# A change to a kernel

A Trainium2 kernel in raw Bass. Each change is traced through the code before it is run; then its result is given, and at the end why.

## The inputs

From the reference program:

~~~python
kernel_name = 'mk_cond_seq_d1_seqx_r4_96e6b1'
~~~

The reference program's inputs, by name, type and shape:

~~~text
x: float32 [8, 512, 256]
cond_1024: float32 [8, 256]
L0_cond_Wc: float32 [256, 1536]
L0_cond_bc: float32 [1536]
L0_cond_Wq: float32 [256, 256]
L0_cond_bq: float32 [256]
L0_cond_Wk: float32 [256, 256]
L0_cond_bk: float32 [256]
L0_cond_Wv: float32 [256, 256]
L0_cond_bv: float32 [256]
L0_cond_Wo: float32 [256, 256]
L0_cond_bo: float32 [256]
L0_cond_W1: float32 [256, 1024]
L0_cond_b1: float32 [1024]
L0_cond_W2: float32 [1024, 256]
L0_cond_b2: float32 [256]
~~~

## The kernel

This version passes the check below. Parts that the changes do not touch are left out, as marked.

~~~python
from contextlib import ExitStack
import concourse.bass as bass
from concourse import mybir
F32 = mybir.dt.float32
F32R = mybir.dt.float32r
BF16 = mybir.dt.bfloat16
ALU = mybir.AluOpType
ACT = mybir.ActivationFunctionType
AXX = mybir.AxisListType.X
NB, S, H = 8, 512, 256
NH, DH = 16, 16
MLP = 4 * H
P = 128
KC = H // P
TT = S // P
JT = MLP // P
NSLOT = 6
STACKED = 2 * NSLOT * 16
PART_SLOTS = (((0, 3, 5), (1, 4), (2,)), ((2, 4, 5), (1, 3), (0,)))
MROW = NSLOT * DH
KROWS = MROW + 2
G = 4
NG = NH // G
STEPS = NG * TT
EPS = 1e-5
ORDER = (0, 2, 1, 3)
QK_BANKS = (4, 5, 2, 3)
DOWN_BANK = 2
MOD_BANKS = (1, 6, 7)
C_BLOCKS = (1, 1) + (3,) * (STEPS - 4) + (4, 3)
TURN_BLOCKS, QK_BLOCKS, V_BLOCKS = (1, 1), (0, 1, 0, 1), (0, 1, 0, 1)
UP_BLOCKS, DOWN_BLOCKS = (1, 1, 1), (2, 2, 2, 2, 2, 0, 0, 0)
EARLY_FIRST, EARLY_TURN, EARLY_MID, EARLY_QK, EARLY_V = 2, (4, 0), 3, (0, 2, 0, 2), (1, 1, 1, 1)
assert sum(map(sum, (C_BLOCKS, TURN_BLOCKS, QK_BLOCKS, V_BLOCKS, UP_BLOCKS, DOWN_BLOCKS))) == NH * TT
HALF, EXTRA = NH * TT // 2, 8
OLD_BLOCKS = (4,) * 6 + (0,) * (STEPS - 6)
NEW_BLOCKS = (0,) * 6 + (4,) * (STEPS - 6)
OLD_TURN = 5
def max_banks(*stretches):
    used, bank_of, back = {}, [], []
    for n, banks in enumerate(banks for banks, blocks in stretches for _ in range(blocks)):
        bank = min(banks, key=lambda b: used.get(b, -1))
        bank_of.append(bank)
        back.append(n - used[bank] if bank in used else 0)
        used[bank] = n
    return tuple(bank_of), tuple(back)
def attention(blocks):
    for s, n in enumerate(blocks):
        alone = n if s < 2 or s % TT == 1 else min(n, 2) if s % TT == 2 else 0
        yield (6, 7), alone
        yield (6, 7, 5 - (s - 1) // TT % 2), n - alone
MAX_FIRST = max_banks(((6, 7, 0, 1), HALF + 2), ((6, 7, 5), EXTRA - 2), *attention(OLD_BLOCKS))
MAX_SECOND = max_banks(*attention(NEW_BLOCKS), ((6, 7, 0, 1), NH * TT - sum(NEW_BLOCKS)))
MAX_STEADY = max_banks(*attention(C_BLOCKS), ((6, 7), NH * TT - sum(C_BLOCKS)))
assert HALF + EXTRA + sum(OLD_BLOCKS) == NH * TT and OLD_TURN < STEPS // 2
IDLE_START, IDLE_ATTENTION = (10, 2, 3, 6), (2, 4)
WO_AT, TURN_AT = 2, 6
LAST_TURN_AT, LAST_UP_AT = 4, 7
LAST_NORM_AT = 5
LAST_UP_BANKS, LAST_LEAD = (6, 7, 0, 1), 4
HB, HR = 2, 3
SH1, SC1, G1, SH2, SC2, G2 = range(6)
def dit_block(nc, x, c, Wc, bc, Wq, bq, Wk, bk, Wv, bv, Wo, bo, W1, b1, W2, b2, out,
              c6_scr, y_scr, r_scr):
    with ExitStack() as ctx:
        def sb(name, shape, dt=F32):
            return ctx.enter_context(nc.sbuf_tensor(name, shape, dt))
        def sem(name):
            return ctx.enter_context(nc.semaphore(name))
        ps = ctx.enter_context(nc.psum_tensor("ps", [P, 8, 512], F32))
        wqkvo = [sb(f"wqkvo_{n}", [P, 4, KC, H], F32R) for n in ("hi", "lo")]
        w1 = [sb(f"w1_{n}", [P, KC, MLP], F32R) for n in ("hi", "lo")]
        w2 = [sb(f"w2_{n}", [P, JT, H], F32R) for n in ("hi", "lo")]
        bo_b = sb("bo_b", [P, H])
        b2_b = sb("b2_b", [P, H])
        bias_t = sb("bias_t", [P, 3 * KC + JT])
# ... lines 77 to 82 left out
        mod = sb("mod", [P, 12, NB])
        xa = sb("xa", [P, TT, H])
        xn = [xa, sb("xn2", [P, TT, H])]
        stats = [sb(f"stats{n}", [P, TT, 6]) for n in (1, 2)]
# ... lines 87 to 122 left out
        xd = sb("xd", [P, TT, H])
        x1 = sb("x1", [P, TT, H])
        hb = z1
        hh = sb("hh", [P, HR, S], F32R)
        hl = sb("hl", [P, HR, S], F32R)
        osb = xn[1]
# ... lines 129 to 143 left out
        stat_done = [sem(f"stat_done{n}") for n in (1, 2)]
        rstd_done = [sem(f"rstd_done{n}") for n in (1, 2)]
        xn_done = [sem(f"xn_done{n}") for n in (1, 2)]
        tp_done = [sem(f"tp_done{n}") for n in (1, 2)]
        z_done = [sem(f"z_done{n}") for n in (1, 2)]
        zh_done = [sem(f"zh_done{n}") for n in (1, 2)]
# ... lines 150 to 176 left out
        yl_done = sem("yl_done")
        wo_done = sem("wo_done")
        gbo_done = sem("gbo_done")
        xg_done = sem("xg_done")
        x1_gated = sem("x1_gated")
        x1_done = sem("x1_done")
        gb2_done = sem("gb2_done")
        x1g_done = sem("x1g_done")
        w1_done = sem("w1_done")
        gelu_done = sem("gelu_done")
        hh_done = sem("hh_done")
        hl_done = sem("hl_done")
        w2_done = sem("w2_done")
        o_gated = sem("o_gated")
        o_done = sem("o_done")
        last_half, last_normed = sem("last_half"), sem("last_normed")
        last_den_loaded = [sem(f"last_den_loaded{k}") for k in range(KC)]
        last_loaded = [sem(f"last_loaded{k}") for k in range(KC)]
        out_written = sem("out_written")
        def schedule(step, engine):
            for i in range(-2, NB + 1):
                step(i, i % 2)
        def runs(i, lag):
            return not isinstance(i, int) or 0 <= i + lag < NB
        def later(i, lag, n):
            return not isinstance(i, int) or i + lag >= n
        def final(b):
            return isinstance(b, int) and b == NB - 1
        def z_of(n, b):
            return rb if n == 1 and final(b) else z[n]
        def zh_of(n, b):
            return zh[0] if final(b) else zh[n]
        def zl_of(n, b):
            return zl[0] if final(b) else zl[n]
        def xn_of(n, b):
            if n == 0 and at(b, 1):
                return x1
            return xd if n == 1 and final(b) else xn[n]
        def x1_of(b):
            return xa if final(b) else x1
        def at(b, n):
            return isinstance(b, int) and b == n
        def turn_blocks(i):
            return EARLY_TURN if early(i) else TURN_BLOCKS
        def qk_blocks(i):
            return QK_BLOCKS if later(i, 0, 1) else EARLY_QK
        def mid_blocks(i):
            return 0 if later(i, 0, 1) else EARLY_MID
        def v_blocks(i):
            return V_BLOCKS if later(i, 0, 1) else EARLY_V
        def max_of(b):
            return MAX_STEADY if later(b, 0, 2) else MAX_SECOND if later(b, 0, 1) else MAX_FIRST
        def c_blocks(i, s):
            return (OLD_BLOCKS[s], NEW_BLOCKS[s]) if isinstance(i, int) and i == 0 else (0, C_BLOCKS[s])
        def tail_blocks(i):
            new = NEW_BLOCKS if isinstance(i, int) and i == 0 else C_BLOCKS
            return NH * TT - mid_blocks(i) - sum(map(sum, (new, TURN_BLOCKS, qk_blocks(i), v_blocks(i))))
        def relieved(n, b):
            return n == 0 and (at(b, 0) or at(b, 1) or at(b, 2)) or n == 1 and final(b)
        def spared(b):
            return at(b, 1) or at(b, 2)
        def up_banks(b):
            return LAST_UP_BANKS if isinstance(b, int) and b >= NB - 2 else (4, 5)
        def early(i):
            return isinstance(i, int) and i < 0
        block = ctx.enter_context(nc.Block())
        @block.sync
        def _(sp):
            sp.dma_start(stage[0:NB, 1, 0:H], c).then_inc(c_loaded, 16)
            sp.dma_start(xa[:], x[0].rearrange("(t p) f -> p t f", p=P)).then_inc(xa_loaded, 16)
            for k in range(KC):
                sp.dma_start(wc_half[k][:, 0:2 * H], Wc[k * P:(k + 1) * P, 0:2 * H]).then_inc(wc_loaded[0], 16)
            sp.dma_start(stage[0:NB, 1, 256:256 + 6 * H], bc.rearrange("(o f) -> o f", o=1).broadcast_to([NB, 6 * H]))\
                .then_inc(bc_loaded, 16)
            def qkvo_weights(n, w, loaded):
                sp.dma_start(stage[:, 0, n * 512:(n + 1) * 512].rearrange("p (c f) -> p c f", c=KC),
                             w.rearrange("(c p) f -> p c f", p=P)).then_inc(loaded, 16)
# ... lines 254 to 256 left out
            for b, rows in ((bq, KC), (bk, KC), (bv, KC), (b1, JT)):
                sp.dma_start(stage[row:row + rows, 1, 1792:1920], b.rearrange("(c p) -> c p", p=P)).then_inc(bias_loaded, 16)
                row += rows
            sp.dma_start(x1[:], x[1].rearrange("(t p) f -> p t f", p=P)).then_inc(xb_loaded, 16)
# ... lines 261 to 270 left out
            def modulation_rows():
                sp.wait_ge(c6_added, 2)
                sp.dma_start(c6_scr[:], stage[0:NB, 1, 256:256 + 6 * H]).then_inc(c6_written, 16)
            def step(i, par):
                if runs(i, 2) and not early(i):
                    b = i + 2
                    sp.wait_ge(tp_done[0], b)
                    sp.dma_start(xa[:], x[bass.ds(b, 1)].rearrange("o (t p) f -> p (o t) f", p=P)).then_inc(xa_loaded, 16)
                if runs(i, 0):
                    if later(i, 0, 1):
                        sp.wait_ge(x1_done, i)
                    sp.dma_start(xd[:], x[bass.ds(i, 1)].rearrange("o (t p) f -> p (o t) f", p=P)).then_inc(xd_loaded, 16)
                    sp.dma_start(ga[:], c6_scr[bass.ds(i, 1), G1 * H:(G1 + 1) * H].broadcast_to([P, H])).then_inc(ga_loaded, 16)
                if runs(i, -1):
# ... lines 285 to 287 left out
                def load_maxima(stack, first, last, loaded):
                    for n in range(2):
                        sp.dma_start(stack[MROW + n:MROW + n + 1, first:last, :], mrow[0:last - first, n, :]).then_inc(loaded, 16)
# ... lines 291 to 293 left out
                def last_outputs():
                    for g in range(NG):
# ... lines 296 to 306 left out
                        sp.wait_ge(r_written, 16 * (i + k) + 16)
                        sp.dma_start(last_rb[:, k, :], r_scr[8 * k:8 * k + 8].unsqueeze(1).broadcast_to([8, DH, S])).then_inc(last_loaded[k], 16)
                if final(i):
                    last_outputs()
                elif runs(i, 0):
# ... lines 312 to 316 left out
                    sp.dma_start(den, y_scr[:, DH, :].rearrange("h (a s) -> h a s", s=NH * S // P)).then_inc(den_loaded, 16)
                    sp.wait_ge(xg_done, i + 1)
                    for k in range(KC):
                        sp.dma_start(yc[:, k, :], y_scr[8 * k:8 * k + 8, 0:DH, :]).then_inc(yc_loaded, 16)
                def fill_stack(b, n, which=(0, 1, 2)):
                    j = ORDER[n]
                    w, m = divmod(j, KC)
                    stack = (qst, kst)[w][par]
                    for part in which:
                        sp.wait_ge((part_h, part_m, part_l)[part], 4 * b + n + 1)
                        for slot in PART_SLOTS[w][part]:
                            sp.dma_start(stack[slot:MROW:NSLOT, 8 * m:8 * m + 8, :], parts[:, j, part, :]).then_inc(stack_loaded[m], 16)
# ... lines 329 to 350 left out
                if runs(i, 2) and not (early(i) and later(i, 2, 1)):
                    fill_stack(i + 2, 2, (0,))
                if runs(i, 0) and not final(i):
                    sp.wait_ge(r_written, 16 * i + 16)
                    for k in range(KC):
                        sp.dma_start(rb[:, k, :], r_scr[8 * k:8 * k + 8].unsqueeze(1).broadcast_to([8, DH, S])).then_inc(rb_loaded, 16)
                if runs(i, 2) and not (early(i) and later(i, 2, 1)):
                    fill_stack(i + 2, 2, (1, 2))
                    fill_stack(i + 2, 3)
                if early(i) and not later(i, 2, 1):
                    modulation_rows()
                if runs(i, 1) and not early(i):
                    sp.wait_ge(mrow_done, 2 * i + 4)
                    load_maxima(qst[1 - par], 0, NH, m_loaded)
                if final(i - 1):
                    for n in range(2):
                        rows = out[i - 1].rearrange("(t p) f -> p t f", p=P)
                        sp.wait_ge(o_done, i + n)
                        sp.dma_start(rows[:, 2 * n:2 * n + 2, :], osb[:, 2 * n:2 * n + 2, :]).then_inc(out_written, 16)
                elif runs(i, -1):
                    sp.wait_ge(o_done, i)
                    sp.dma_start(out[bass.ds(i - 1, 1)].rearrange("o (t p) f -> p (o t) f", p=P), osb[:]).then_inc(out_written, 16)
            schedule(step, sp)
            sp.wait_ge(out_written, 16 * NB + 16)
        @block.gpsimd
        def _(pool):
            pool.memset(ident[:], 0.0).then_inc(ident_set, 1)
            pool.wait_ge(ident_set, 1)
            pool.affine_select(out=ident[:], in_=ident[:], compare_op=ALU.not_equal, fill=1.0, base=0,
                               pattern=[[-1, P]], channel_multiplier=1).then_inc(ident_set, 1)
            pool.memset(warm[:], 0.0).then_inc(warm_set, 1)
            pool.memset(mhalf[:], -0.5).then_inc(const_set, 1)
            pool.wait_ge(const_set, 1)
            def mlp_weights(n):
                pool.wait_ge(mlp_split, n + 1)
                for f in (slice(0, 1024), slice(1024, 2048)):
                    pool.tensor_tensor(w_mlp_low[n][:, f], mlp_stage[:, 2048 * n:][:, f], w_mlp_high[n][:, f].bitcast(F32), ALU.subtract)\
                        .then_inc(low_split, 1)
            def value_weights():
                w = slice(2, 4)
                pool.wait_ge(vo_split, 1)
                pool.tensor_tensor(wqkvo[1][:, w].rearrange("p n c f -> p (n c f)"), stage[:, 0, 1024:2048],
                                   wqkvo[0][:, w].rearrange("p n c f -> p (n c f)").bitcast(F32), ALU.subtract).then_inc(vo_split, 1)
            def norm(n, b):
                pool.wait_ge(stat_done[n], 3 * b + 3)
                pool.tensor_tensor(rstd[n][:], vare[n][:], mhalf[:], ALU.pow).then_inc(rstd_done[n], 1)
            def z_lo(n, b):
                pool.wait_ge(zh_done[n], 2 * b + 2)
                pool.wait_ge(z_done[n], 2 * b + 2)
                pool.tensor_tensor(zl[n][:], z[n][:], zh[n][:].bitcast(F32), ALU.subtract).then_inc(zl_done[n], 1)
            def step(i, par):
                if runs(i, -1) and not final(i - 1):
# ... lines 403 to 409 left out
                def add_b2():
                    pool.wait_ge(gm_loaded, 16 * i)
                    pool.wait_ge(row_biases_loaded, 32)
                    pool.wait_ge(yh_done, i)
                    pool.wait_ge(yl_done, i)
                    pool.tensor_tensor(gbias, gm[:], b2_b[:], ALU.mult).then_inc(gb2_done, 1)
                    pool.wait_ge(gb2_done, i)
                    pool.wait_ge(xn_done[1], i)
                    pool.tensor_tensor(x1_of(i - 1)[:], x1_of(i - 1)[:], gbias.unsqueeze(1).broadcast_to([P, TT, H]),
                                       ALU.add).then_inc(x1g_done, 1)
                if runs(i, -1) and not final(i - 1):
                    add_b2()
                if runs(i, 0):
                    pool.wait_ge(ga_loaded, 16 * i + 16)
                    pool.wait_ge(row_biases_loaded, 32)
                    if later(i, 0, 1):
                        pool.wait_ge(x1g_done, i)
                    pool.tensor_tensor(gbias, ga[:], bo_b[:], ALU.mult).then_inc(gbo_done, 1)
                    pool.wait_ge(gbo_done, i + 1)
                    pool.wait_ge(xd_loaded, 16 * i + 16)
                    if runs(i, 2):
                        pool.wait_ge(xn_done[0], i + 3)
                    pool.tensor_tensor(xd[:], xd[:], gbias.unsqueeze(1).broadcast_to([P, TT, H]), ALU.add).then_inc(xg_done, 1)
                if early(i) and later(i, 2, 1):
                    pool.wait_ge(xn_done[0], 2)
                    mlp_weights(0)
                if runs(i, 2):
                    b = i + 2
                    for n, j in enumerate(ORDER):
                        if n == 2 and runs(i, -1):
                            z_lo(1, i - 1)
                        pool.wait_ge(rest_done, 4 * b + n + 1)
                        if spared(b):
                            pool.tensor_tensor(rest[:, n % 2, :], rest[:, n % 2, :], parts[:, j, 0, :], ALU.subtract).then_inc(rest_set, 1)
                            pool.wait_ge(rest_set, 4 * (b - 1) + n + 1)
                        pool.wait_ge(part_m, 4 * b + n + 1)
                        pool.tensor_tensor(parts[:, j, 2, :], rest[:, n % 2, :], parts[:, j, 1, :], ALU.subtract).then_inc(part_l, 1)
                    if early(i) and later(i, 2, 1):
                        mlp_weights(1)
                        pool.wait_ge(c6_done, 2)
                        for n in range(2):
                            pool.memset(vaug[n][:, :, :, DH:], 1.0).then_inc(ones_set, 1)
                if runs(i, -1):
                    b = i - 1
                    for j in range(JT):
                        pool.wait_ge(hh_done, JT * b + j + 1)
                        pool.tensor_tensor(hl[:, j % HR, :], hb[:, j % HB, :], hh[:, j % HR, :].bitcast(F32), ALU.subtract).then_inc(hl_done, 1)
                        if final(i) and j == LAST_NORM_AT:
                            norm(1, i)
                        if final(b) and j == JT // 2:
                            add_b2()
                if runs(i, 0) and not final(i):
                    pool.wait_ge(x1_gated, i + 1)
                    pool.tensor_tensor(x1[:], x1[:], xd[:], ALU.add).then_inc(x1_done, 1)
            schedule(step, pool)
        @block.scalar
        def _(act):
            act.wait_ge(warm_set, 1)
            act.wait_ge(c_turned, 1)
            act.activation(z[0][:, 0, 0:KC * NB], ps[:, 0, 0:KC * NB], ACT.Exp, scale=-1.0).then_inc(c_exp, 1)
            act.wait_ge(const_set, 1)
            act.activation(kst[0][MROW:KROWS, :, :], mhalf[MROW:KROWS, 0:1].unsqueeze(2).broadcast_to([KROWS - MROW, NH, S]), ACT.Copy,
                           scale=2.0).then_inc(krows_set, 1)
            def load_table(func):
                act.activation(warm[:, 1:2], warm[:, 0:1], func)
            def modulate(n, b, banks, shift, scale):
                act.wait_ge(tp_done[n], b + 1)
                if n == 1 and later(b, 3, 3) and (not isinstance(b, int) or b + 3 < NB):
                    act.wait_ge(zl_done[0], b + 4)
                if n == 0 and later(b, -4, 0):
                    act.wait_ge(hl_done, JT * (b - 3))
                if n == 1 and later(b, -1, 0):
                    act.wait_ge(hl_done, JT * b)
                if n == 0 and later(b, 0, 1):
                    act.wait_ge(zl_done[0], b)
                for out, done in (((zh_of(n, b), zh_done[n]),) if relieved(n, b) else ()) + ((z_of(n, b), z_done[n]),):
                    for k in range(KC):
                        act.activation(out[:, k, :], ps[:, banks + k, :], ACT.Identity, bias=mod[:, 2 * shift + k, bass.ds(b, 1)],
                                       scale=mod[:, 2 * scale + k, bass.ds(b, 1)]).then_inc(done, 1)
            def evacuate_y(b, g):
                act.wait_ge(pv_done, STEPS * b + TT * g + TT)
                if g >= 2:
                    act.wait_ge(y_written[g % 2], 32 * b + 16)
                elif later(b, 0, 1):
                    act.wait_ge(yn_done, b)
                act.activation(ysb[:, g % 2, :], ps[:, 4 + g % 2, :], ACT.Copy).then_inc(y_evac, 1)
            def step(i, par):
                if runs(i, 0):
                    for m in range(KC):
                        act.wait_ge(stack_loaded[m], STACKED * (i + 2) if runs(i, 1) else STACKED * NB)
                    for s in range(STEPS):
                        for p in range(2):
# ... lines 502 to 542 left out
                if runs(i, -1):
# ... lines 544 to 546 left out
                    for j in range(JT):
                        act.wait_ge(w1_done, JT * b + j + 1)
                        if j >= HB or final(b):
                            act.wait_ge(hl_done, JT * b + j - HB + 1)
                        else:
                            act.wait_ge(zl_done[1], i)
                        act.activation(hb[:, j % HB, :], ps[:, up_banks(b)[j % len(up_banks(b))], :], ACT.Gelu, bias=b1_t[:, j:j + 1]).then_inc(gelu_done, 1)
                    if runs(i, 1):
                        load_table(ACT.Exp)
# ... lines 556 to 559 left out
        def _(pe):
            def three(out_, ah, al, bh, bl, start, stop=True):
                for n, (a, b) in enumerate(((ah, bh), (ah, bl), (al, bh))):
                    m = pe.matmul(out_, a, b, start=start and n == 0, stop=stop and n == 2, skip_group_check=True)
                return m
            def idle(products, bank):
                for _ in range(products):
                    pe.matmul(ps[:, bank, 0:P], ident[:], ident[:], start=True, stop=True)
# ... lines 568 to 572 left out
            def modulation(chunks):
                pe.wait_ge(wc_loaded[min(chunks[0], 1)], 16 * KC)
                for n in chunks:
                    for k in range(KC):
                        m = pe.matmul(ps[0:NB, MOD_BANKS[n], :], yc[:, 1, k * NB:(k + 1) * NB],
                                      wc_half[k][:, n * 512:(n + 1) * 512], start=k == 0, stop=k == KC - 1)
                m.then_inc(c6_done, 1)
            def turn_modulation(turn, first, last):
                pe.wait_ge(c6_added, turn)
                for n in range(first, last):
                    m = pe.transpose(ps[:, 0, 64 + n * NB:64 + (n + 1) * NB], stage[0:NB, 1, 256 + n * P:256 + (n + 1) * P], ident[0:NB, 0:NB])
                m.then_inc(mod_turned, 1)
# ... lines 585 to 593 left out
            def transposes(n, b, bank):
                pe.wait_ge(xn_done[n], b + 1)
                for k in range(KC):
                    for t in range(TT):
                        m = pe.transpose(ps[:, bank + k, t * P:(t + 1) * P], xn_of(n, b)[:, t, k * P:(k + 1) * P], ident[:])
                m.then_inc(tp_done[n], 1)
            block_at = [0]
            def columns(out, weights, moving):
                for n in range(4):
                    m = pe.matmul(out[32 * n:32 * n + 32, :], weights[:, 32 * n:32 * n + 32], moving, start=True, stop=True,
                                  skip_group_check=True)
                return m
            def whole(out, weights, moving):
                return pe.matmul(out, weights, moving, start=True, stop=True)
            spare_used = {}
            def spare_free(bank):
                if bank in spare_used:
                    pe.wait_ge(max_done, spare_used.pop(bank))
# ... lines 612 to 629 left out
            def turn_maxima(i, first=0, last=NH, turned=mt_done, bank=6):
                if runs(i, 1):
                    pe.wait_ge(max_done, 64 * (i + 1) + TT * last)
                    if bank == 4:
                        pe.wait_ge(vaug_done, 4)
                    for t in range(TT):
                        m = pe.transpose(ps[0:last - first, bank, t * P:(t + 1) * P], mx[:, t, first:last], ident[:])
                    m.then_inc(turned, 1)
# ... lines 638 to 650 left out
            def transposed_scores(b, par, s, p, product=whole):
                g, kt = s // TT, s % TT
                for q in (2 * p, 2 * p + 1):
                    m = product(ps[:, q, :], kst[par][0:KROWS, G * g + q, kt * P:(kt + 1) * P], qst[par][0:KROWS, G * g + q, :])
                m.then_inc(st_done, 1)
            def first_transposed(b, par, p):
                if p == 0:
                    if later(b, 0, 1):
                        pe.wait_ge(m_loaded, 32 * (b + 1))
                    else:
                        pe.wait_ge(half_loaded, 32)
                    if at(b, 1):
                        pe.wait_ge(krows_copied, 16)
                    pe.wait_ge(part_l, 4 * (b + 2) if runs(b, 1) else 4 * NB)
                elif later(b, 0, 2):
                    pe.wait_ge(o_gated, b - 1)
                transposed_scores(b, par, 0, p)
            def step(i, par):
# ... lines 669 to 708 left out
                        def between(first, last):
                            scores(i - 1, 1 - par, min(last, old) - first, columns)
                            scores(i, par, min(last, old + new) - max(first, old), columns)
# ... lines 712 to 752 left out
                if has_a:
# ... lines 754 to 757 left out
                    for m in range(2):
                        for w in range(2):
# ... lines 760 to 762 left out
                            for k in range(KC):
                                if m == 0 and w == 0:
                                    pe.wait_ge(zh_done[0], 2 * b + k + 1)
                                for n in range(2):
                                    pe.matmul(ps[:, QK_BANKS[2 * m + w], :], wqkvo[n][:, w, k, m * P:(m + 1) * P], zh[0][:, k, :],
# ... lines 768 to 806 left out
                                pe.matmul(ps[:, bank + t // 2, (t % 2) * H:(t % 2 + 1) * H], yh[:, k, f], wqkvo[n][:, 3, k, :],
                                          start=k == 0 and n == 0 and t % 2 == 0, stop=False, skip_group_check=True)
                    if has_mlp and not final(i):
                        first_transposed(i + 1, 1 - par, 1)
                    pe.wait_ge(yl_done, i + 2 if final(i) else i + 1)
                    for t in range(TT):
                        f = slice(t * P, (t + 1) * P)
                        for k in range(KC):
                            m = pe.matmul(ps[:, bank + t // 2, (t % 2) * H:(t % 2 + 1) * H], yl[:, k, f], wqkvo[0][:, 3, k, :],
                                          start=False, stop=k == KC - 1, skip_group_check=True)
                        if t % 2:
                            m.then_inc(wo_done, 1)
                if has_mlp:
                    b = i - 1
                    def down(j):
                        pe.wait_ge(hl_done, JT * b + j + 1)
                        if j == 0:
                            pe.wait_ge(rest_done, 4 * (i + 3) if has_a else 4 * NB)
                            pe.wait_ge(part_m, 4 * (i + 3) if has_a else 4 * NB)
                            if final(b):
                                pe.wait_ge(o_gated, b)
                        for t in range(TT):
                            f = slice(t * P, (t + 1) * P)
                            m = three(ps[:, DOWN_BANK + t // 2, (t % 2) * H:(t % 2 + 1) * H], hh[:, j % HR, f], hl[:, j % HR, f],
                                      w2[0][:, j, :], w2[1][:, j, :], j == 0 and t % 2 == 0, j == JT - 1)
                            if final(b) and j == JT - 1 and t == 1:
                                m.then_inc(last_half, 1)
                        m.then_inc(w2_done, 1)
                    lead = LAST_LEAD if final(i) or final(b) else 3
                    if final(b):
                        for which in (range(2 * KC), range(2 * KC, 3 * KC)):
                            for j in range(3):
                                up(j, which)
                        up(3)
                    else:
                        for j in range(2 if final(i) else 0, lead):
                            up(j)
                            if not final(i):
                                scores(i, par, UP_BLOCKS[j])
                    for j in range(JT):
                        down(j)
                        scores(i, par, DOWN_BLOCKS[j])
# ... lines 849 to 854 left out
                        if final(i) and j == TURN_AT:
                            pe.wait_ge(x1_gated, NB + 1)
                            transposes(1, i, 4)
                elif early(i):
# ... lines 859 to 881 left out
        def _(dve):
            dve.wait_ge(c_exp, 1)
            e = z[0][:, 0, 0:KC * NB]
            dve.tensor_scalar(e, e, 1.0, None, ALU.add).then_inc(silu_done, 1)
            dve.wait_ge(silu_done, 1)
            dve.reciprocal(z[0][:, 0, 64:64 + KC * NB], e).then_inc(silu_done, 1)
            dve.wait_ge(silu_done, 2)
            dve.tensor_tensor(yc[:, 1, 0:KC * NB], ps[:, 0, 0:KC * NB], z[0][:, 0, 64:64 + KC * NB], ALU.mult).then_inc(silu_done, 1)
            def statistics(n, b, src, t):
                if t == 0:
                    if later(b, 0, 1):
                        dve.wait_ge(xn_done[n], b)
                    if n == 1:
                        dve.wait_ge(x1_done, b + 2 if final(b) else b + 1)
                    elif at(b, 1):
                        dve.wait_ge(xb_loaded, 16)
                    else:
                        dve.wait_ge(xa_loaded, 16 if at(b, 0) else 16 * b)
                m = dve.bn_stats(stats[n][:, t, :], src[:, t, :])
                if t == TT - 1:
                    m.then_inc(stat_done[n], 1)
            def variance(n, b):
                dve.wait_ge(stat_done[n], 3 * b + 1)
                dve.memset(vare[n][:], EPS)
                for t in range(TT):
                    m = dve.bn_aggr(mv[n][:, t, :], stats[n][:, t, :])
                m.then_inc(stat_done[n], 1)
                dve.wait_ge(stat_done[n], 3 * b + 2)
                dve.tensor_tensor(vare[n][:], mv[n][:, :, 1], vare[n][:], ALU.add).then_inc(stat_done[n], 1)
            def normalise(n, b, src, t):
                if t == 0:
                    dve.wait_ge(rstd_done[n], b + 1)
                    if n == 1 and later(b, 0, 1) and not final(b):
                        dve.wait_ge(out_written, 16 * b)
                    dve.wait_ge(stat_done[n], 3 * b + 3)
                m = dve.tensor_scalar(xn_of(n, b)[:, t, :], src[:, t, :], mv[n][:, t, 0:1], rstd[n][:, t:t + 1],
                                      ALU.subtract, ALU.mult)
                if t == TT - 1:
                    m.then_inc(xn_done[n], 1)
            def norm_piece(n, b, src, k):
                if k < TT:
                    statistics(n, b, src, k)
                elif k == TT:
                    variance(n, b)
                elif k > TT:
                    normalise(n, b, src, k - TT - 1)
            def add_c6(turn, first, banks):
                c6 = stage[0:NB, 1, 256 + first:256 + first + 512 * len(banks)]
                dve.wait_ge(c6_done, turn)
                dve.wait_ge(bc_loaded, 16)
                dve.tensor_tensor(c6, ps[0:NB, banks[0]:banks[-1] + 1, :].rearrange("p n f -> p (n f)"), c6, ALU.add).then_inc(c6_added, 1)
            def set_modulation(turn, first, last, scale):
                dve.wait_ge(mod_turned, turn)
                dve.tensor_copy(mod[:, first:last, :].rearrange("p n b -> p (n b)"), ps[:, 0, 64 + first * NB:64 + last * NB]).then_inc(mod_set, 1)
                dve.wait_ge(mod_set, 2 * turn - 1)
                dve.tensor_scalar(mod[:, 2 * scale:2 * scale + 2, :], mod[:, 2 * scale:2 * scale + 2, :], 1.0, None, ALU.add).then_inc(mod_set, 1)
            def query_weights():
                w = slice(0, 2)
                src = stage[:, 0, 0:1024]
                dve.wait_ge(wqkvo_loaded[0], 32)
                dve.tensor_copy(wqkvo[0][:, w].rearrange("p n c f -> p (n c f)"), src).then_inc(w_split, 1)
                dve.wait_ge(w_split, 1)
                dve.tensor_tensor(wqkvo[1][:, w].rearrange("p n c f -> p (n c f)"), src,
                                  wqkvo[0][:, w].rearrange("p n c f -> p (n c f)").bitcast(F32), ALU.subtract).then_inc(w_split, 1)
            for t in range(TT):
                statistics(0, 0, xa, t)
# ... lines 948 to 957 left out
            def row_max(i, blocks):
                if not runs(i, 1):
                    return
                banks, _ = max_of(i + 1)
                for _ in range(blocks):
                    n = block_at[0]
                    block_at[0] = (n + 1) % (NH * TT)
                    if n == 0 and later(i, 1, 1):
                        dve.wait_ge(mt_done, i + 1)
                    dve.wait_ge(s_done, 64 * (i + 1) + n + 1)
                    h, t = n // TT, n % TT
                    dve.tensor_reduce(mx[:, t, h:h + 1], ps[:, banks[n], :], AXX, ALU.max).then_inc(max_done, 1)
            def z_hi(n, b):
                if relieved(n, b):
                    return
                for k in range(KC):
                    dve.wait_ge(z_done[n], 2 * b + k + 1)
                    dve.tensor_copy(zh_of(n, b)[:, k, :], z_of(n, b)[:, k, :]).then_inc(zh_done[n], 1)
            def z_lo(n, b):
                dve.wait_ge(zh_done[n], 2 * (b + 1))
                dve.wait_ge(z_done[n], 2 * (b + 1))
                dve.tensor_tensor(zl_of(n, b)[:], z_of(n, b)[:], zh_of(n, b)[:].bitcast(F32), ALU.subtract).then_inc(zl_done[n], 1)
            def last_evacuate(g):
                dve.wait_ge(pv_done, STEPS * (NB - 1) + TT * g + TT)
                dve.tensor_copy(last_ysb[:, g, :], ps[:, 4 + g % 2, :]).then_inc(y_evac, 1)
            def last_modulate(b):
                dve.wait_ge(tp_done[1], b + 1)
                dve.wait_ge(zl_done[0], NB)
                dve.wait_ge(hl_done, JT * b)
                for out, done in ((zh[1], zh_done[1]), (z[1], z_done[1])):
                    for k in range(KC):
                        dve.tensor_scalar(out[:, k, :], ps[:, up_banks(b)[k], :], mod[:, 2 * SC2 + k, b:b + 1], mod[:, 2 * SH2 + k, b:b + 1],
                                          ALU.mult, ALU.add).then_inc(done, 1)
            def last_reciprocal(k):
                dve.wait_ge(last_den_loaded[k], 32)
                dve.reciprocal(last_rec[:, k, :], last_den[:, k, :]).then_inc(rec_done, 1)
            def last_norm(k):
                dve.wait_ge(last_loaded[k], 32)
                dve.tensor_tensor(last_yc[:, k, :], last_yc[:, k, :], last_rb[:, k, :], ALU.mult).then_inc(last_normed, 1)
                dve.wait_ge(last_normed, k + 1)
                dve.tensor_scalar(yh[:, k, :], last_yc[:, k, :], bv_t[:, k:k + 1], None, ALU.add).then_inc(yh_done, 1)
                dve.wait_ge(yh_done, NB + k)
                dve.scalar_tensor_tensor(out=yl[:, k, :], in0=last_yc[:, k, :], scalar=bv_t[:, k:k + 1], in1=yh[:, k, :].bitcast(F32),
                                         op0=ALU.add, op1=ALU.subtract).then_inc(yl_done, 1)
            def maxima_rows(i, heads=NH, turned=mt_done, done=mrow_done, bank=6):
                if not runs(i, 1):
                    return
# ... lines 1005 to 1010 left out
                else:
                    dve.wait_ge(turned, 1)
                dve.tensor_copy(mrow[0:heads, 0, :], ps[0:heads, bank, :]).then_inc(done, 1)
                dve.wait_ge(done, 2 * (i + 1) + 1)
                dve.tensor_tensor(mrow[0:heads, 1, :], ps[0:heads, bank, :], mrow[0:heads, 0, :], ALU.subtract).then_inc(done, 1)
            def step(i, par):
                has_b, has_c, has_a, has_mlp = runs(i, 1), runs(i, 0), runs(i, 2), runs(i, -1)
# ... lines 1018 to 1063 left out
                def rest_of(b, n):
# ... lines 1065 to 1068 left out
                    dve.scalar_tensor_tensor(out=parts[:, j, 1, :], in0=ps[:, QK_BANKS[n], :], scalar=bqk[:, j // 2, j % 2:j % 2 + 1],
                                             in1=parts[:, j, 0, :], op0=ALU.add, op1=ALU.subtract).then_inc(part_m, 1)
                    if spared(b):
                        return
                    if n >= 2:
                        dve.wait_ge(part_l, 4 * b + n - 1)
                    dve.scalar_tensor_tensor(out=rest[:, n % 2, :], in0=ps[:, QK_BANKS[n], :], scalar=bqk[:, j // 2, j % 2:j % 2 + 1],
                                             in1=parts[:, j, 0, :], op0=ALU.add, op1=ALU.subtract).then_inc(rest_done, 1)
                for n in range(4):
                    if n == 3:
# ... lines 1079 to 1092 left out
                def y_norm(part):
                    if part == 0:
                        dve.wait_ge(yc_loaded, 32 * (i + 1))
                        dve.wait_ge(rb_loaded, 32 * (i + 1))
                        dve.tensor_tensor(yc[:], yc[:], rb[:], ALU.mult).then_inc(yn_done, 1)
                    if part == 1:
                        dve.wait_ge(v_done, 2 * (i + 3) if has_a else 2 * NB)
                        dve.wait_ge(yn_done, i + 1)
                        for k in range(KC):
                            m = dve.tensor_scalar(yh[:, k, :], yc[:, k, :], bv_t[:, k:k + 1], None, ALU.add)
                        m.then_inc(yh_done, 1)
                    if part == 2:
                        dve.wait_ge(yh_done, i + 1)
                        for k in range(KC):
                            m = dve.scalar_tensor_tensor(out=yl[:, k, :], in0=yc[:, k, :], scalar=bv_t[:, k:k + 1],
                                                         in1=yh[:, k, :].bitcast(F32), op0=ALU.add, op1=ALU.subtract)
                        m.then_inc(yl_done, 1)
                def last_residual(n):
                    ts = slice(2 * n, 2 * n + 2)
                    dve.wait_ge(wo_done, 2 * i + n + 1)
                    dve.wait_ge(xg_done, i + 1)
                    dve.tensor_tensor(xa[:, ts, :], ps[:, 4 + n, :].rearrange("p (t f) -> p t f", t=2),
                                      ga[:].unsqueeze(1).broadcast_to([P, 2, H]), ALU.mult).then_inc(x1_gated, 1)
                    dve.wait_ge(x1_gated, i + n + 1)
                    dve.tensor_tensor(xa[:, ts, :], xa[:, ts, :], xd[:, ts, :], ALU.add).then_inc(x1_done, 1)
                def residual(wo_out):
                    dve.wait_ge(wo_done, 2 * (i + 1))
                    dve.wait_ge(xg_done, i + 1)
                    if later(i, 0, 1):
                        dve.wait_ge(o_done, i)
                    dve.tensor_tensor(x1_of(i)[:], wo_out.rearrange("p n (t f) -> p (n t) f", t=2),
                                      ga[:].unsqueeze(1).broadcast_to([P, TT, H]), ALU.mult).then_inc(x1_gated, 1)
                    if final(i):
                        dve.wait_ge(x1_gated, i + 1)
                        dve.tensor_tensor(x1_of(i)[:], x1_of(i)[:], xd[:], ALU.add).then_inc(x1_done, 1)
                if has_mlp:
                    b = i - 1
                    row_max(i, UP_BLOCKS[0])
                    for j in range(JT):
                        dve.wait_ge(gelu_done, JT * b + j + 1)
                        if j >= HR:
                            dve.wait_ge(w2_done, JT * b + j - HR + 1)
                        elif later(i, -1, 1):
                            dve.wait_ge(w2_done, JT * b)
                        dve.tensor_copy(hh[:, j % HR, :], hb[:, j % HB, :]).then_inc(hh_done, 1)
                        if j + 1 < len(UP_BLOCKS):
                            row_max(i, UP_BLOCKS[j + 1])
                        elif j >= 2:
                            row_max(i, DOWN_BLOCKS[j - 2])
                        if j == JT - 1:
                            maxima_rows(i)
                        if j >= 5 and has_c and not final(i):
                            y_norm(j - 5)
                        if final(i) and j == 1:
                            last_reciprocal(1)
                        if final(i) and j == 4:
                            last_norm(1)
                        if final(i) and j == LAST_NORM_AT:
                            for n in range(2):
                                last_residual(n)
                            for t in range(TT):
                                statistics(1, i, xa, t)
                            variance(1, i)
                        if final(i) and j == LAST_NORM_AT + 1:
                            for t in range(TT):
                                normalise(1, i, xa, t)
                        if final(i) and j == JT - 1:
                            z_lo(1, i)
                    for n in range(2 if final(b) else 1):
                        ts, banks = (slice(2 * n, 2 * n + 2), slice(DOWN_BANK + n, DOWN_BANK + n + 1)) if final(b) else \
                            (slice(0, TT), slice(DOWN_BANK, DOWN_BANK + 2))
                        if final(b) and n == 0:
                            dve.wait_ge(last_half, 1)
                        else:
                            dve.wait_ge(w2_done, JT * i)
                        dve.tensor_tensor(osb[:, ts, :], ps[:, banks, :].rearrange("p n (t f) -> p (n t) f", t=2),
                                          gm[:].unsqueeze(1).broadcast_to([P, ts.stop - ts.start, H]), ALU.mult).then_inc(o_gated, 1)
                        dve.wait_ge(o_gated, i + n)
                        dve.wait_ge(x1g_done, i)
                        dve.tensor_tensor(osb[:, ts, :], osb[:, ts, :], x1_of(b)[:, ts, :], ALU.add).then_inc(o_done, 1)
                else:
                    if early(i):
                        row_max(i, HALF + 2 - block_at[0])
                        maxima_rows(i, NH // 2, half_turned, half_rows, 4)
                        row_max(i, EXTRA - 2)
                    else:
                        row_max(i, tail_blocks(i))
                        maxima_rows(i)
                    if has_c:
                        for part in range(3):
                            y_norm(part)
                if has_c and not final(i):
                    residual(ps[:, 4:6, :])
            schedule(step, dve)
_INS = ["x", "cond_1024"] + ["L0_cond_" + n for n in ("Wc", "bc", "Wq", "bq", "Wk", "bk", "Wv", "bv", "Wo", "bo", "W1", "b1", "W2", "b2")]
QK_FEATURES = tuple("L0_cond_" + n for n in ("Wq", "bq", "Wk", "bk"))
def kernel(**inputs):
# ... lines 1190 to 1195 left out
    for name in _INS:
# ... lines 1197 to 1201 left out
        args.append(nc.dram_tensor(f"in_{name}_dram", a.shape, _mybir.dt.from_np(a.dtype), kind="ExternalInput").ap())
    args.append(nc.dram_tensor("out_0_dram", (NB, S, H), _mybir.dt.float32, kind="ExternalOutput").ap())
    args.append(nc.dram_tensor("c6_scratch", (NB, 6 * H), _mybir.dt.float32).ap())
    args.append(nc.dram_tensor("y_scratch", (NH, 2 * DH, S), _mybir.dt.float32).ap())
    args.append(nc.dram_tensor("r_scratch", (NH, S), _mybir.dt.float32).ap())
# ... lines 1207 to 1210 left out
~~~

## The check

Each version is built for the chip and then run in the instruction-level simulator with its race detector on. The run must end, and the outputs must be finite and agree with the reference within bounds. A version can fail by a data race, a semaphore race, a deadlock, NaN or inf, wrong values, a read of memory that it has not written, or a refusal by the build. The simulator fills memory that was never written with NaN and refuses most reads of bytes that still belong to an earlier tile. The race detector takes semaphore waits and drains, with what follows from them, as order. Queue order serves between TensorE's matmuls and transposes, except in the row-tile case below; on another engine it does not order a compute instruction's write after an earlier compute instruction's read, whatever the distance. It also counts as data races, when nothing orders them, two engines on one PSUM bank and 32-partition quadrant, reads included; two matmuls from different row tiles of one tiling mode into one bank and quadrant; and two Pool instructions in which different Q7 cores both read or both write the same 16 partitions, the cores being counted from each operand's start partition. A wait on an engine's compute instruction covers its earlier compute instructions. Most reads of SBUF or PSUM bytes last written under another tensor's name are refused, padding included.

## Change 1, to the kernel above

~~~diff
--- before.py
+++ after.py
@@ -58,6 +58,7 @@
 LAST_TURN_AT, LAST_UP_AT = 4, 7
 LAST_NORM_AT = 5
 LAST_UP_BANKS, LAST_LEAD = (6, 7, 0, 1), 4
+LAST_ROWS, LAST_TILE_BANK = (slice(0, 2), slice(2, 3), slice(3, 4)), 4
 HB, HR = 2, 3
 SH1, SC1, G1, SH2, SC2, G2 = range(6)
 def dit_block(nc, x, c, Wc, bc, Wq, bq, Wk, bk, Wv, bv, Wo, bo, W1, b1, W2, b2, out,
@@ -189,7 +190,8 @@
         w2_done = sem("w2_done")
         o_gated = sem("o_gated")
         o_done = sem("o_done")
-        last_half, last_normed = sem("last_half"), sem("last_normed")
+        last_added = sem("last_added")
+        last_part, last_normed = sem("last_part"), sem("last_normed")
         last_den_loaded = [sem(f"last_den_loaded{k}") for k in range(KC)]
         last_loaded = [sem(f"last_loaded{k}") for k in range(KC)]
         out_written = sem("out_written")
@@ -363,15 +365,15 @@
                     sp.wait_ge(mrow_done, 2 * i + 4)
                     load_maxima(qst[1 - par], 0, NH, m_loaded)
                 if final(i - 1):
-                    for n in range(2):
+                    for n, ts in enumerate(LAST_ROWS):
                         rows = out[i - 1].rearrange("(t p) f -> p t f", p=P)
                         sp.wait_ge(o_done, i + n)
-                        sp.dma_start(rows[:, 2 * n:2 * n + 2, :], osb[:, 2 * n:2 * n + 2, :]).then_inc(out_written, 16)
+                        sp.dma_start(rows[:, ts, :], osb[:, ts, :]).then_inc(out_written, 16)
                 elif runs(i, -1):
                     sp.wait_ge(o_done, i)
                     sp.dma_start(out[bass.ds(i - 1, 1)].rearrange("o (t p) f -> p (o t) f", p=P), osb[:]).then_inc(out_written, 16)
             schedule(step, sp)
-            sp.wait_ge(out_written, 16 * NB + 16)
+            sp.wait_ge(out_written, 16 * NB + 32)
         @block.gpsimd
         def _(pool):
             pool.memset(ident[:], 0.0).then_inc(ident_set, 1)
@@ -452,10 +454,15 @@
                 if runs(i, -1):
                     b = i - 1
                     for j in range(JT):
+                        if final(i) and j == LAST_NORM_AT:
+                            pool.wait_ge(x1_gated, i + 1)
+                            pool.wait_ge(xg_done, i + 1)
+                            pool.tensor_tensor(xa[:, 0:2, :], xa[:, 0:2, :], xd[:, 0:2, :], ALU.add).then_inc(x1_done, 1)
+                        if final(i) and j == LAST_NORM_AT + 1:
+                            norm(1, i)
+                            continue
                         pool.wait_ge(hh_done, JT * b + j + 1)
                         pool.tensor_tensor(hl[:, j % HR, :], hb[:, j % HB, :], hh[:, j % HR, :].bitcast(F32), ALU.subtract).then_inc(hl_done, 1)
-                        if final(i) and j == LAST_NORM_AT:
-                            norm(1, i)
                         if final(b) and j == JT // 2:
                             add_b2()
                 if runs(i, 0) and not final(i):
@@ -483,7 +490,7 @@
                 if n == 0 and later(b, 0, 1):
                     act.wait_ge(zl_done[0], b)
                 for out, done in (((zh_of(n, b), zh_done[n]),) if relieved(n, b) else ()) + ((z_of(n, b), z_done[n]),):
-                    for k in range(KC):
+                    for k in range(1 if n == 1 and final(b) else KC):
                         act.activation(out[:, k, :], ps[:, banks + k, :], ACT.Identity, bias=mod[:, 2 * shift + k, bass.ds(b, 1)],
                                        scale=mod[:, 2 * scale + k, bass.ds(b, 1)]).then_inc(done, 1)
             def evacuate_y(b, g):
@@ -827,10 +834,12 @@
                                 pe.wait_ge(o_gated, b)
                         for t in range(TT):
                             f = slice(t * P, (t + 1) * P)
-                            m = three(ps[:, DOWN_BANK + t // 2, (t % 2) * H:(t % 2 + 1) * H], hh[:, j % HR, f], hl[:, j % HR, f],
-                                      w2[0][:, j, :], w2[1][:, j, :], j == 0 and t % 2 == 0, j == JT - 1)
-                            if final(b) and j == JT - 1 and t == 1:
-                                m.then_inc(last_half, 1)
+                            alone = final(b) and t == TT - 1
+                            sums = ps[:, LAST_TILE_BANK, 0:H] if alone else ps[:, DOWN_BANK + t // 2, (t % 2) * H:(t % 2 + 1) * H]
+                            m = three(sums, hh[:, j % HR, f], hl[:, j % HR, f], w2[0][:, j, :], w2[1][:, j, :],
+                                      j == 0 and (alone or t % 2 == 0), j == JT - 1)
+                            if final(b) and j == JT - 1 and t in (1, 2):
+                                m.then_inc(last_part, 1)
                         m.then_inc(w2_done, 1)
                     lead = LAST_LEAD if final(i) or final(b) else 3
                     if final(b):
@@ -1113,8 +1122,24 @@
                     dve.wait_ge(xg_done, i + 1)
                     dve.tensor_tensor(xa[:, ts, :], ps[:, 4 + n, :].rearrange("p (t f) -> p t f", t=2),
                                       ga[:].unsqueeze(1).broadcast_to([P, 2, H]), ALU.mult).then_inc(x1_gated, 1)
-                    dve.wait_ge(x1_gated, i + n + 1)
-                    dve.tensor_tensor(xa[:, ts, :], xa[:, ts, :], xd[:, ts, :], ALU.add).then_inc(x1_done, 1)
+                    if n == 1:
+                        dve.wait_ge(x1_gated, i + n + 1)
+                        dve.tensor_tensor(xa[:, ts, :], xa[:, ts, :], xd[:, ts, :], ALU.add).then_inc(last_added, 1)
+                def last_statistics():
+                    dve.wait_ge(last_added, 1)
+                    for t in (2, 3):
+                        dve.bn_stats(stats[1][:, t, :], xa[:, t, :])
+                    dve.wait_ge(x1_done, NB)
+                    dve.bn_stats(stats[1][:, 0, :], xa[:, 0, :])
+                    dve.bn_stats(stats[1][:, 1, :], xa[:, 1, :]).then_inc(stat_done[1], 1)
+                def last_modulate_second():
+                    dve.wait_ge(tp_done[1], NB)
+                    for out, done in ((zh_of(1, i), zh_done[1]), (z_of(1, i), z_done[1])):
+                        dve.tensor_scalar(out[:, 1, :], ps[:, 5, :], mod[:, 2 * SC2 + 1, i:i + 1], mod[:, 2 * SH2 + 1, i:i + 1],
+                                          ALU.mult, ALU.add).then_inc(done, 1)
+                def output_sum(b, ts):
+                    dve.wait_ge(x1g_done, b + 1)
+                    dve.tensor_tensor(osb[:, ts, :], osb[:, ts, :], x1_of(b)[:, ts, :], ALU.add).then_inc(o_done, 1)
                 def residual(wo_out):
                     dve.wait_ge(wo_done, 2 * (i + 1))
                     dve.wait_ge(xg_done, i + 1)
@@ -1150,26 +1175,34 @@
                         if final(i) and j == LAST_NORM_AT:
                             for n in range(2):
                                 last_residual(n)
-                            for t in range(TT):
-                                statistics(1, i, xa, t)
+                            last_statistics()
                             variance(1, i)
                         if final(i) and j == LAST_NORM_AT + 1:
+                            dve.wait_ge(hh_done, JT * b + j + 1)
+                            dve.tensor_tensor(hl[:, j % HR, :], hb[:, j % HB, :], hh[:, j % HR, :].bitcast(F32), ALU.subtract).then_inc(hl_done, 1)
+                        if final(i) and j == JT - 1:
                             for t in range(TT):
                                 normalise(1, i, xa, t)
-                        if final(i) and j == JT - 1:
+                            last_modulate_second()
                             z_lo(1, i)
-                    for n in range(2 if final(b) else 1):
-                        ts, banks = (slice(2 * n, 2 * n + 2), slice(DOWN_BANK + n, DOWN_BANK + n + 1)) if final(b) else \
-                            (slice(0, TT), slice(DOWN_BANK, DOWN_BANK + 2))
-                        if final(b) and n == 0:
-                            dve.wait_ge(last_half, 1)
+                        if final(b) and j == 1:
+                            output_sum(b - 1, slice(0, TT))
+                    for n in range(3 if final(b) else 1):
+                        if final(b):
+                            ts, sums = LAST_ROWS[n], ps[:, (DOWN_BANK, DOWN_BANK + 1, LAST_TILE_BANK)[n], 0:(2, 1, 1)[n] * H].unsqueeze(1)
+                        else:
+                            ts, sums = slice(0, TT), ps[:, DOWN_BANK:DOWN_BANK + 2, :]
+                        if final(b) and n < 2:
+                            dve.wait_ge(last_part, n + 1)
                         else:
                             dve.wait_ge(w2_done, JT * i)
-                        dve.tensor_tensor(osb[:, ts, :], ps[:, banks, :].rearrange("p n (t f) -> p (n t) f", t=2),
+                        if final(b) and n == 0:
+                            dve.wait_ge(out_written, 16 * b)
+                        dve.tensor_tensor(osb[:, ts, :], sums.rearrange("p n (t f) -> p (n t) f", f=H),
                                           gm[:].unsqueeze(1).broadcast_to([P, ts.stop - ts.start, H]), ALU.mult).then_inc(o_gated, 1)
                         dve.wait_ge(o_gated, i + n)
-                        dve.wait_ge(x1g_done, i)
-                        dve.tensor_tensor(osb[:, ts, :], osb[:, ts, :], x1_of(b)[:, ts, :], ALU.add).then_inc(o_done, 1)
+                        if not final(i):
+                            output_sum(b, ts)
                 else:
                     if early(i):
                         row_max(i, HALF + 2 - block_at[0])
~~~

### Trace

1. The hunks, in the diff's order.
 - New `LAST_ROWS` (tiles 0:2, 2:3, 3:4) and `LAST_TILE_BANK = 4`.
 - Semaphore `last_half` gives way to `last_part`; `last_added` is new.
 - SP: three final stores out of `osb`; closing `out_written` count 16*8+32.
 - Pool, step i=7: at j=5 it adds `xd` into `xa[:, 0:2]` (`x1_done`); at j=6 it runs `norm(1, 7)` and skips its `hl` subtraction.
 - ACT: `modulate(1, 7)` does k=0 only.
 - PE, final MLP: token tile 3 accumulates in bank 4; `last_part` is raised at t=1 and t=2.
 - DVE: split residual, `last_statistics`, `last_modulate_second`, delayed `output_sum`, `hl` for j=6 (`hl_done`), normalisation moved to j=7, three output pieces.

2. Output counts. Is `o_done` still consistent? Blocks 0 to 5 give 6. At i=7 the sum is skipped, and at i=8, j=1, `output_sum(b - 1, ...)` gives 7. The three pieces then give 8, 9, 10, which match SP's `i + n` with i=8. SP at step 7 waits for 7 as its last act there. DVE at step 8, j=1 waits `x1g_done` 7, raised by Pool's `add_b2` of step 7, so no printed cycle arises. `out_written` reaches 7*16 + 48 = 160, the new closing value.

3. Reuse of `osb`. Can the first final piece overwrite it while out[6] is being stored? `dve.wait_ge(out_written, 16 * b)` asks 112, which is all seven earlier stores, and no later store can start before `o_done` 8. Closed. `o_gated` runs 7 at step 7, then 8, 9, 10, matching `i + n`.

4. Split of the down sums. Tiles 0,1 sit in bank 2, tile 2 in bank 3, tile 3 in bank 4. At j=0 the starts are at t=0, t=2 and t=3; each clears only its own bank's bits, as the Trainium skill's PSUM page states for `first_mm`. `last_part` 1 comes after the last write to bank 2, 2 after bank 3, and `w2_done` 64 after bank 4. The operands are [P,1,512], [P,1,256], [P,1,256], rearranged with f=256 to 2, 1 and 1 tiles. Shapes agree and no bank is read while PE still fills it.

5. Residual at i=7. `x1_gated` stands at 7; the n=0 gating makes 8, n=1 makes 9. Pool waits for 8 and `xg_done` 8, adds tiles 0:2 and makes `x1_done` 8. DVE adds tiles 2:4 after 9 and raises `last_added`. `last_statistics` waits `last_added` before tiles 2,3 and `x1_done` 8 before tiles 0,1. The dropped `xn_done[1]` wait guarded `stats[1]`; its old readers, the `bn_aggr` of block 6, are covered by DVE's own `stat_done` 20 wait. Counts then run 22, 23, 24, and `norm` waits 24. Normalisation overwrites `xd` at j=7, after Pool's read (`x1_done`) and DVE's read (`last_added`). Does Pool at j=5 block the chain? DVE's j=5 copy needs `w2_done` 51, that is down(2), which does not need Pool's j=5. No cycle shows.

6. The moved `hl` for j=6. Base count is JT*6 = 48. Pool raises `hl_done` for j=0..5, to 54; DVE raises it for j=6; Pool for j=7. Is DVE's increment ordered after Pool's for j=5? Pool's order is: wait `x1_gated` 8, add, raise `x1_done`, wait `hh_done` 54, subtract for j=5, raise `hl_done`.
 DVE's waits before its own j=6 increment:
 - `x1_done` 8: covers Pool only up to the add, which precedes the j=5 subtraction;
 - `stat_done[1]`: DVE's own;
 - `gelu_done` 55: ACT's gelu j=6 waited `hl_done` 48 + 6 - 2 + 1 = 53, that is Pool's j=4;
 - `w2_done` 48 + 6 - 3 + 1 = 52: PE's down(3), which waited `hl_done` 52;
 - `hh_done` 55: DVE's own.
 None reaches Pool's j=5 increment.

7. Who waits on the ambiguous value? PE's down(5) executes `pe.wait_ge(hl_done, JT * b + j + 1)` = 54, and ACT's gelu j=7 waits 48 + 7 - 2 + 1 = 54. With 53 reached, either Pool's j=5 or DVE's j=6 increment makes 54. If DVE's comes first, PE reads `hl[:, 2]` before Pool has written it for j=5, and ACT overwrites `hb[:, 1]` while Pool still reads it. Even where Pool happens to be faster, DVE's increment has no order against those waits. The PE lines that place up(6) are left out, so an extra order through `gelu_done` is not excluded. The printed start fills `up` up to 3 ahead of the loop, with `lead` 4, which suggests up(6) well before down(5).

8. The following value. Could Pool's j=7 increment stand in for DVE's j=6? Pool waits `hh_done` 56, DVE's j=7 copy, which covers DVE's earlier subtraction. So 55 and 56 are sound; only 54 is open. Buffers for DVE's j=6: `hl[:, 0]` was last read by down(3), covered by `w2_done` 52; `hb[:, 0]` is rewritten by step 8's first gelu only after `hl_done` 55.

9. Split modulation. ACT reads bank 4 for k=0, DVE bank 5 for k=1, both after `tp_done[1]` 8, so no bank is shared. The two engines now each raise `zh_done[1]` and `z_done[1]` once, from 14 to 16, unordered with each other. `z_lo` on DVE waits 16 on both, so it needs both. If PE's `up` waits for 15 on k=0, the same ambiguity occurs; those lines are left out, so this stays open. `mod[:, 2 * SC2 + 1, i:i + 1]` is a legal per-partition scalar, and ACT and DVE may both read PSUM.

10. Weighing. Output counts, PSUM banks, residual order and deadlock checks close. The `hl_done` counter, now fed by Pool and DVE with no order between the j=5 and j=6 increments, leaves the wait for 54 meetable by different increments. The resulting overlap on `hb` and `hl` follows from that wait, so the semaphore race is the fault expected first. The remaining doubt is the unseen placement of `up`.

Verdict before the run: it fails with a semaphore race (chance of passing: 14 in 100).

### Result

The version failed with a semaphore race.

~~~text
SemaphoreRace: DVE (I-11543) increments semaphore 191:hl_done from 54 to 55 and is not ordered after Activation (I-2318)'s wait for it >= 54, which can be met by Pool (I-1047) (incremented it to 54) and also by this update: on hardware the wait may pass after either.
~~~

## Trying a fix

Steps 6 and 7 found this: hl_done 54 belongs to Pool's j=5, and DVE's j=6 increment can replace it for Activation's wait. DVE must wait for 54. Step 9's zh_done[1] and z_done[1] pair has the same slip; DVE waits for 15 there.

~~~diff
--- before.py
+++ after.py
@@ -1136,4 +1136,5 @@
                     dve.wait_ge(tp_done[1], NB)
                     for out, done in ((zh_of(1, i), zh_done[1]), (z_of(1, i), z_done[1])):
+                        dve.wait_ge(done, 2 * i + 1)
                         dve.tensor_scalar(out[:, 1, :], ps[:, 5, :], mod[:, 2 * SC2 + 1, i:i + 1], mod[:, 2 * SH2 + 1, i:i + 1],
                                           ALU.mult, ALU.add).then_inc(done, 1)
@@ -1180,4 +1181,5 @@
                         if final(i) and j == LAST_NORM_AT + 1:
                             dve.wait_ge(hh_done, JT * b + j + 1)
+                            dve.wait_ge(hl_done, JT * b + j)
                             dve.tensor_tensor(hl[:, j % HR, :], hb[:, j % HB, :], hh[:, j % HR, :].bitcast(F32), ALU.subtract).then_inc(hl_done, 1)
                         if final(i) and j == JT - 1:
~~~

DVE's increment to 55 now follows Pool's to 54, and its increments to 16 follow Activation's to 15. Pool's j=5 needs only earlier DVE work, and z_lo already needed both 16s, so neither wait should close a cycle. The left-out placement of up(7) before the PE's wait for the later normalisation, and a race hidden behind the first, remain the risk. Chance of passing: 77 in 100.

The patched version passed the check.

The run confirms that the `hl_done` wait removes the reported race; the patched version was not run on a chip. DVE's j=6 subtraction stays, but gives up its overlap with Pool's j=5 subtraction.

"Step 9's zh_done[1] and z_done[1] pair has the same slip" is a guess: no printed line of the failed version waits for 15. That hunk, untested alone, orders DVE's halves behind ACT's, giving up overlap no run showed unsafe.

## Why change 1 failed

The deciding rule, that a wait may not be met by different unordered increments, is the checker's, from the message. An increment that a `wait_ge` did not count is safe when ordered after that wait or after the increments it counted. In the kernel before the change Pool alone raised `hl_done`, in queue order.

On a chip the early reads and overwrites of step 7 could follow; how likely that order is no run shows.

The trace in hindsight. The forecast was right. Steps 6 and 7 decided it: values 53, 54 and the wait for 54 recount correctly, and the message names ACT's wait of step 7.

Step 8 holds in "So 55 and 56 are sound; only 54 is open": 55 can be reached only after both increments, because Pool's j=7 is ordered after DVE's j=6.

Step 7's placement of `up(6)` and step 9's `up` waits on `zh_done` rested on left-out lines. The patched version orders step 9's increments, so its run does not settle whether they were a fault without that order.

To carry over. When part of a loop's work moves to a second engine, check for every waited value of the shared semaphore, here 54, that each increment the wait does not count is ordered after the wait or after the increments it counts; where one is not, add a wait that orders it or use a separate counter.
